# First block's expert masks and split activations produced on chip instead of through DRAM and a staging buffer

A Trainium2 kernel in raw Bass, reviewed for correctness before it was run.

## The reference

~~~python
import numpy as np
import jax
import jax.numpy as jnp
def _softmax(x, axis=-1):
    return jax.nn.softmax(x, axis=axis)
def _gelu(x):
    return jax.nn.gelu(x, approximate=True)
def _silu(x):
    return jax.nn.silu(x)
def _sigmoid(x):
    return jax.nn.sigmoid(x)
def _layernorm(x, axis=-1, eps=1e-05):
    m = jnp.mean(x, axis=axis, keepdims=True)
    v = jnp.var(x, axis=axis, keepdims=True)
    return (x - m) / jnp.sqrt(v + eps)
def _scatter_add(tgt, idx, src, axis=0):
    return tgt.at[idx].add(src)
def _segment_sum(src, seg, n):
    return jax.ops.segment_sum(src, seg, n)
kernel_name = 'mk_xattn_ffn_d1_seqx_r4_c2f571'
def setup_inputs(seed: int=0):
    np.random.seed(seed)
    _w = jnp.asarray
    def _rec_inputs():
        import jax
        import jax.numpy as jnp
        _rk = jax.random.key(seed)
        x = -0.000125 + 0.9999 * jax.random.normal(jax.random.fold_in(_rk, 1), (8, 512, 512), jnp.float32)
        _lenS = 512 - jax.random.randint(jax.random.fold_in(_rk, 7), (8,), 0, max(1, 512 // 4) + 1, jnp.int32)
        _lenS2 = 64 - jax.random.randint(jax.random.fold_in(_rk, 8), (8,), 0, max(1, 64 // 4) + 1, jnp.int32)
        _ctx_2048P = jax.random.normal(jax.random.fold_in(_rk, 11), (8, 16, 512), jnp.float32)
        _ctx_2048c = jax.random.dirichlet(jax.random.fold_in(_rk, 511), 0.3 * jnp.ones((16,), jnp.float32), (8, 64))
        _ctx_2048t = jnp.einsum('bsk,bkd->bsd', _ctx_2048c, _ctx_2048P)
        _ctx_2048t = _ctx_2048t * jax.lax.rsqrt(jnp.mean(jnp.square(_ctx_2048t)) + 1e-12) * 0.953939
        ctx_2048 = 0.00222621 + 0.99962 * (_ctx_2048t + 0.3 * jax.random.normal(jax.random.fold_in(_rk, 611), (8, 64, 512), jnp.float32))
        itok_Sx4_0_63 = jax.random.randint(jax.random.fold_in(_rk, 12), (512, 4), 0, 64, jnp.int32)
        return (x, ctx_2048, itok_Sx4_0_63)
    x, ctx_2048, itok_Sx4_0_63 = _rec_inputs()
    def _L0_xattn_setup():
        import math
        import jax, jax.numpy as jnp
        import numpy as np
        B, S, D, N, K, TOPK = (4, 1024, 512, 64, 4, 2)
        key = jax.random.key(seed)
        k0, k1, k2, k3, k4 = jax.random.split(key, 5)
        token_states = jax.random.normal(k0, (B, S, D), dtype=jnp.float32)
        set_states = jax.random.normal(k1, (B, N, D), dtype=jnp.float32)
        desc_router = jax.random.normal(k2, (N, D), dtype=jnp.float32)
        token_to_sets = jax.random.randint(k3, (S, K), 0, N)
        bound = 1.0 / math.sqrt(D)
        W_q = jax.random.uniform(k4, (D, D), jnp.float32, -bound, bound)
        b_q = jnp.zeros((D,), jnp.float32)
        return {'token_states': token_states, 'set_states': set_states, 'desc_router': desc_router, 'W_q': W_q, 'b_q': b_q, 'token_to_sets': token_to_sets}
    _L0_xattn_all = _L0_xattn_setup()
    _L0_xattn_in = {k: v for k, v in _L0_xattn_all.items() if k in ('desc_router', 'W_q', 'b_q')}
    del _L0_xattn_all
    def _L0_ffn_setup():
        import jax, jax.numpy as jnp
        import numpy as np
        B, S, H, F, E, R, K = (2, 256, 512, 1792, 8, 32, 2)
        def _gather_slot(a_all, e):
            return jnp.take_along_axis(a_all, e[:, None, None], axis=1)[:, 0]
        key = jax.random.key(seed)
        ks = jax.random.split(key, 12)
        sc = 0.02
        n = lambda k, shape, s: jax.random.normal(k, shape, dtype=jnp.float32) * s
        return {'hidden_states': n(ks[0], (B, S, H), 1.0), 'Wg': n(ks[1], (E, H), sc), 'W1': n(ks[2], (F, H), sc), 'W2': n(ks[3], (H, F), sc), 'W3': n(ks[4], (F, H), sc), 'A1': n(ks[5], (E, R, H), sc), 'B1': n(ks[6], (E, F, R), sc), 'A2': n(ks[7], (E, R, F), sc), 'B2': n(ks[8], (E, H, R), sc), 'A3': n(ks[9], (E, R, H), sc), 'B3': n(ks[10], (E, F, R), sc)}
    _L0_ffn_all = _L0_ffn_setup()
    _L0_ffn_in = {k: v for k, v in _L0_ffn_all.items() if k in ('Wg', 'W1', 'W2', 'W3', 'A1', 'B1', 'A2', 'B2', 'A3', 'B3')}
    del _L0_ffn_all
    return {'x': x, 'ctx_2048': ctx_2048, 'itok_Sx4_0_63': itok_Sx4_0_63, 'L0_xattn_desc_router': _L0_xattn_in['desc_router'], 'L0_xattn_W_q': _L0_xattn_in['W_q'], 'L0_xattn_b_q': _L0_xattn_in['b_q'], 'L0_ffn_Wg': _L0_ffn_in['Wg'], 'L0_ffn_W1': _L0_ffn_in['W1'], 'L0_ffn_W2': _L0_ffn_in['W2'], 'L0_ffn_W3': _L0_ffn_in['W3'], 'L0_ffn_A1': _L0_ffn_in['A1'], 'L0_ffn_B1': _L0_ffn_in['B1'], 'L0_ffn_A2': _L0_ffn_in['A2'], 'L0_ffn_B2': _L0_ffn_in['B2'], 'L0_ffn_A3': _L0_ffn_in['A3'], 'L0_ffn_B3': _L0_ffn_in['B3']}
def reference(x, ctx_2048, itok_Sx4_0_63, L0_xattn_desc_router, L0_xattn_W_q, L0_xattn_b_q, L0_ffn_Wg, L0_ffn_W1, L0_ffn_W2, L0_ffn_W3, L0_ffn_A1, L0_ffn_B1, L0_ffn_A2, L0_ffn_B2, L0_ffn_A3, L0_ffn_B3):
    import jax
    import jax.numpy as jnp
    def _L0_xattn_ref(token_states, set_states, desc_router, W_q, b_q, token_to_sets):
        import math
        import jax, jax.numpy as jnp
        import numpy as np
        B, S, D, N, K, TOPK = (4, 1024, 512, 64, 4, 2)
        batch, seq_len, d = token_states.shape
        num_sets = set_states.shape[1]
        scale = 1.0 / math.sqrt(d)
        q = jnp.einsum('bsd,ed->bse', token_states, W_q) + b_q
        scores = jnp.einsum('bse,ne->bsn', q, desc_router) * scale
        valid = token_to_sets >= 0
        mask = ((token_to_sets[:, :, None] == jnp.arange(num_sets)[None, None, :]) & valid[:, :, None]).any(axis=1)
        neg_inf = jnp.array(-jnp.inf, scores.dtype)
        scores = jnp.where(mask[None, :, :], scores, neg_inf)
        topk_vals, topk_idx = jax.lax.top_k(scores, TOPK)
        b_i = jnp.arange(batch)[:, None, None]
        s_i = jnp.arange(seq_len)[None, :, None]
        scores = jnp.full_like(scores, neg_inf).at[b_i, s_i, topk_idx].set(topk_vals)
        weights = jax.nn.softmax(scores, axis=-1)
        return jnp.einsum('bsn,bnd->bsd', weights, set_states)
    def _L0_ffn_ref(hidden_states, Wg, W1, W2, W3, A1, B1, A2, B2, A3, B3):
        import jax, jax.numpy as jnp
        import numpy as np
        B, S, H, F, E, R, K = (2, 256, 512, 1792, 8, 32, 2)
        def _gather_slot(a_all, e):
            return jnp.take_along_axis(a_all, e[:, None, None], axis=1)[:, 0]
        b, s, h = hidden_states.shape
        x = hidden_states.reshape(-1, h)
        nE = Wg.shape[0]
        logits = x @ Wg.T
        probs = jax.nn.softmax(logits.astype(jnp.float32), axis=-1)
        rw, sel = jax.lax.top_k(probs, K)
        rw = (rw / rw.sum(axis=-1, keepdims=True)).astype(x.dtype)
        base1 = x @ W1.T
        base3 = x @ W3.T
        a1_all = jnp.einsum('th,erh->ter', x, A1)
        a3_all = jnp.einsum('th,erh->ter', x, A3)
        out = jnp.zeros_like(x)
        for k in range(K):
            e = sel[:, k]
            mask = jax.nn.one_hot(e, nE, dtype=x.dtype)
            a1 = _gather_slot(a1_all, e)
            a3 = _gather_slot(a3_all, e)
            lora1 = jnp.einsum('ter,efr->tf', mask[:, :, None] * a1[:, None, :], B1)
            lora3 = jnp.einsum('ter,efr->tf', mask[:, :, None] * a3[:, None, :], B3)
            x1 = base1 + lora1
            x3 = base3 + lora3
            x2 = jax.nn.silu(x1) * x3
            down = x2 @ W2.T
            a2_all = jnp.einsum('tf,erf->ter', x2, A2)
            a2 = _gather_slot(a2_all, e)
            lora2 = jnp.einsum('ter,ehr->th', mask[:, :, None] * a2[:, None, :], B2)
            out = out + (down + lora2) * rw[:, k:k + 1]
        return out.reshape(b, s, h)
    x = x + _L0_xattn_ref(_layernorm(x, axis=-1), ctx_2048, L0_xattn_desc_router, L0_xattn_W_q, L0_xattn_b_q, itok_Sx4_0_63)
    x = x + _L0_ffn_ref(_layernorm(x, axis=-1), L0_ffn_Wg, L0_ffn_W1, L0_ffn_W2, L0_ffn_W3, L0_ffn_A1, L0_ffn_B1, L0_ffn_A2, L0_ffn_B2, L0_ffn_A3, L0_ffn_B3)
    return x
_drawn_inputs = setup_inputs
def setup_inputs(seed=0):
    import zlib
    import numpy as np
    out = dict(_drawn_inputs(seed))
    spreads = {'L0_xattn_b_q': (0.0, 0.1)}
    factors = {'L0_ffn_Wg': 6.432,
     'L0_ffn_A1': 8.0,
     'L0_ffn_B1': 8.0,
     'L0_ffn_A2': 8.0,
     'L0_ffn_B2': 8.0,
     'L0_ffn_A3': 8.0,
     'L0_ffn_B3': 8.0}
    for name, (base, spread) in spreads.items():
        noise = np.random.default_rng([zlib.crc32(name.encode()), seed]).standard_normal(out[name].shape)
        drawn = base * np.exp(spread * noise) if base else spread * noise
        out[name] = jnp.asarray(drawn.astype(out[name].dtype))
    for name, factor in factors.items():
        out[name] = (out[name] * factor).astype(out[name].dtype)
    return out
~~~

## The kernel before

This version passed the check below.

Parts that the change does not touch are left out, as marked.

~~~python
import concourse.bass as bass
from concourse import mybir
from contextlib import ExitStack
P = 128
B, S, H, F = 8, 512, 512, 1792
N, TOK = 64, 4
E, R = 8, 32
ER = E * R
KC = H // P
TT = S // P
FC = F // P
PAIRS = FC // 2
EPS = 1e-5
FAR = 3.0e38
SCALE = float(H) ** -0.5
MIXED = 2
PURE = B - MIXED
HALF = E // 2
NCLASS = 3
AREA = B * S
C_HOT, C_FOLD, C_RW, C_RS, C_NB, C_ID = 0, 2 * E, 3 * E, 3 * E + 2, 3 * E + 3, 3 * E + 4
TABLE = 32
UPB, DNB, LORA = 2 * KC * P, H, 2 * 2 * P
RING = 5
# ... lines 25 to 29 left out
ALU = mybir.AluOpType
ACT = mybir.ActivationFunctionType
AXIS = mybir.AxisListType
def tiles(b):
    return 2 if b < MIXED else 1
def pair_tiles(b):
    return 2 * tiles(b) + TT
DP_AT = [4]
# ... lines 38 to 45 left out
DP_LATE = dp_a(1, 0)
# ... lines 47 to 50 left out
DP_FREE_AT = [max([q + 1 for q in range(k) if dp_bank(q) == dp_bank(k)], default=0) for k in range(DP_AT[-1])]
W_FIRST = 3
W_PIECES = W_FIRST + 5 * (FC - 1) + 2
# ... lines 54 to 59 left out
W_FREE = {}
# ... lines 61 to 66 left out
W_WIDTH = (H, H, LORA, H, ER)
# ... lines 68 to 72 left out
EX = E + 1
WS = N + EX
GROUPS = ((0, 4), (4, 6), (6, 7), (7, 8))
GROUP_IN = {hi: g for g, (lo, hi) in enumerate(GROUPS[:-1])}
PAD = 8
# ... lines 78 to 88 left out
UNIT_AT = [0]
for _b in range(B):
    UNIT_AT.append(UNIT_AT[-1] + len(masked_units(_b)))
def build(nc, io, out):
    def dram(name, shape, dt=f32):
        return nc.dram_tensor(name, shape, dt, kind="Internal").ap()
# ... lines 95 to 99 left out
    with ExitStack() as ctx:
        def sb(name, shape, dt=f32, at=ctx):
            return at.enter_context(nc.sbuf_tensor(name, shape, dt))
        def pair(name, shape, dt=f32):
            return [sb(f"{name}{j}", shape, dt) for j in range(2)]
        def sem(name):
            return ctx.enter_context(nc.semaphore(name))
        def bank(name):
            return ctx.enter_context(nc.psum_tensor(name, [P, 512], f32))
        ident = sb("ident", [P, P])
        A_sel = sb("A_sel", [P, 2, 2, KC, 2, P], f32r)
        B2_sel = sb("B2_sel", [P, 2, 2, H], f32r)
        upb, upl = [sb("upb0", [P, 2, 2, H], f32r)], [sb("upl0", [P, 2, 2, 2, P], f32r)]
        up_nat, dn_nat = sb("up_nat", [P, UPB + LORA]), sb("dn_nat", [P, DNB + ER])
        acc, tab = [sb("acc0", [P, TT, H])], pair("tab", [P, TT, TABLE])
        xn, xs = pair("xn", [P, H]), sb("xs", [P, KC, S])
        sel_t, hot_t = sb("sel_t", [TABLE, S]), sb("hot_t", [TABLE, S], bf16)
        idx, ids = sb("idx", [P, B * TT], u32), [sb(f"ids{j}", [P, TT], u32) for j in range(2)]
        tsel = sb("tsel", [P, 2, PURE], i32)
        with ExitStack() as early:
            def fr(name, shape, dt=f32):
                return sb(name, shape, dt, early)
            iota_set, iota_exp, iota_cls = fr("iota_set", [P, N]), fr("iota_exp", [P, E]), fr("iota_cls", [P, NCLASS])
            area_at = fr("area_at", [P, NCLASS])
            tri, ones = fr("tri", [P, P]), fr("ones", [P, P])
            at_mixed = fr("at_mixed", [P, MIXED * TT])
            at_pure, pure_no = fr("at_pure", [P, PURE, TT]), fr("pure_no", [P, PURE])
            desc_nat, wg_nat, bq_nat = fr("desc_nat", [N, H]), fr("wg_nat", [E, H]), fr("bq_nat", [KC, P])
            wq_nat, bq_col, bq_wide = fr("wq_nat", [P, KC, H]), fr("bq_col", [P, KC]), fr("bq_wide", [P, KC, P])
            desc_t = fr("desc_t", [P, KC, N])
# ... lines 130 to 152 left out
            MOST = 4 * TT
# ... lines 154 to 214 left out
        wt_ready, whi, wlo = sem("wt_ready"), sem("whi"), sem("wlo")
        ab_out = sem("ab_out")
        up_out = [sem(f"up_out{j}") for j in range(2)]
        dn_out = [sem(f"dn_out{j}") for j in range(2)]
        w1_in, w3_in = [sem(f"w1_in{j}") for j in range(2)], [sem(f"w3_in{j}") for j in range(2)]
        upl_in = [sem(f"upl_in{j}") for j in range(2)]
        dn_in = [sem(f"dn_in{j}") for j in range(2)]
        as_in, bs_in = sem("as_in"), sem("bs_in")
        got, tab_in, ids_done, xr_done = sem("got"), sem("tab_in"), sem("ids_done"), sem("xr_done")
        xst_ready, xst_done = sem("xst_ready"), sem("xst_done")
        selt_ready, selt_done = sem("selt_ready"), sem("selt_done")
        x1_out, cls_zero = sem("x1_out"), sem("cls_zero")
        hot_out, rw_out, mask_in, rw_in = sem("hot_out"), sem("rw_out"), sem("mask_in"), sem("rw_in")
        xt_hi_done, xt_ready = sem("xt_hi_done"), sem("xt_ready")
        dp_ready, dp_free = sem("dp_ready"), sem("dp_free")
        am_raw, amh, am_low = sem("am_raw"), sem("amh"), sem("am_low")
        x1base, x3base, seed1, seed3 = sem("x1base"), sem("x3base"), sem("seed1"), sem("seed3")
        x1a, x1b, x3a, x3b = sem("x1a"), sem("x1b"), sem("x3a"), sem("x3b")
        silu0, silu1 = sem("silu0"), sem("silu1")
        gate, p_done, q_done, s_done = sem("gate"), sem("p_done"), sem("q_done"), sem("s_done")
        ph, qh, sh, sl = sem("ph"), sem("qh"), sem("sh"), sem("sl")
        g_prod, g_done, gh, gl = sem("g_prod"), sem("g_done"), sem("gh"), sem("gl")
        y_out = sem("y_out")
        block = ctx.enter_context(nc.Block())
        xr = io["x"].rearrange("b (i p) h -> b p i h", p=P)
        out_rows = out.rearrange("b s h -> (b s) h")
        @block.sync
        def _(sp):
# ... lines 243 to 265 left out
            def store_up(c):
                j = c % 2
                sp.wait_ge(wlo, w_up_ready(c))
                sp.dma_start(upb_scr[c, :, :], flat(upb[j][:, :, :, :]).rearrange("p m s c -> p (m s c)"))\
                  .then_inc(up_out[j], 16)
# ... lines 271 to 273 left out
            def store_dn(c):
                j = c % 2
                sp.wait_ge(wlo, w_dn_ready(c))
                sp.dma_start(dnb_scr[c, :, :].rearrange("p (s c) -> p s c", s=2), flat(dnb[j][:, :, :]))\
                  .then_inc(dn_out[j], 16)
# ... lines 279 to 341 left out
                    load_x(b + RING)
            sp.wait_ge(x1_out, 16 * B)
            for m, name in enumerate(("A1", "A3")):
                sp.dma_start(row[3][:, m * 2:(m + 1) * 2, :],
                             io[name].rearrange("e r h -> (e r) h").rearrange("(a p) h -> p a h", p=P))\
                  .then_inc(a_in, 16)
            for k in range(KC):
                sp.dma_start(b2_nat(k).rearrange("p (e r) -> p e r", e=E),
                             io["B2"][:, k * P:(k + 1) * P, :].rearrange("e p r -> p e r")).then_inc(b2_in, 16)
            sp.wait_ge(wt_ready, W_FIRST)
            load_up_nat(1)
            sp.wait_ge(small_lo, 6)
            sp.wait_ge(got, 16 * TT)
            for x in range(2):
                sp.dma_start(a_scr[x, :, :], flat(A_sel[:, x, :, :, :, :]).rearrange("p m k s c -> p (m k s c)"))\
                  .then_inc(ab_out, 16)
                sp.dma_start(b2_scr[x, :, :], flat(B2_sel[:, x, :, :]).rearrange("p s c -> p (s c)"))\
                  .then_inc(ab_out, 16)
            store_up(0)
            for c in range(FC):
                if c < FC - 1:
                    if c + 2 < FC:
                        sp.wait_ge(wt_ready, w_piece(c, 2) + 1)
                        load_up_nat(c + 2)
                    store_up(c + 1)
# ... lines 367 to 389 left out
        def _(pool):
            def scatter_rows(g):
# ... lines 392 to 395 left out
                for k in range(first, first + n):
                    pool.indirect_dma_start(
                        out=cls_scr[:, :], out_offset=bass.IndirectOffsetOnAxis(ap=pos_u[:, k:k + 1], axis=0),
                        in_=tbl[:, k, :], in_offset=None).then_inc(scat, 16)
            def gather_tables(b):
                if b >= 2:
# ... lines 402 to 408 left out
                        in_offset=bass.IndirectOffsetOnAxis(ap=idx[:, k:k + 1], axis=0)).then_inc(tab_in, 16)
            def gather_rows(b):
                pool.wait_ge(ids_done, b + 1)
                if b >= 2:
                    pool.wait_ge(y_out, 16 * TT * (b - 1))
                if b == 0:
                    pool.wait_ge(x1_out, 16 * B)
                for i in range(TT):
                    pool.indirect_dma_start(
                        out=acc[b % 2][:, i, :], out_offset=None, in_=x1_scr[:, :],
                        in_offset=bass.IndirectOffsetOnAxis(ap=ids[b % 2][:, i:i + 1], axis=0)).then_inc(got, 16)
            def load_masks(b):
                pool.wait_ge(hot_out, 16 * (b + 1))
                if b >= 2:
                    pool.wait_ge(g_done, 2 * (b - 1))
                for s in range(2):
                    for t in range(2):
                        at = (s * E + t * HALF) if b < MIXED else (2 * E + s * HALF)
                        if t < tiles(b):
                            src = hot_scr[b, at:at + HALF, :]
                            pool.dma_start(mask[b % 2][:, s, t, :],
                                           src.unsqueeze(1).to_broadcast([HALF, R, S])).then_inc(mask_in, 16)
            def store_table(b):
                pool.wait_ge(selt_done, 2 * b + 2)
                pool.dma_start(hot_scr[b, :, :], hot_t[0:3 * E, :]).then_inc(hot_out, 16)
                pool.dma_start(rw_scr[b, :, :], sel_t[C_RW:C_RW + 2, :]).then_inc(rw_out, 16)
            def load_rw(b):
                pool.wait_ge(rw_out, 16 * (b + 1))
                if b:
                    pool.wait_ge(gate, 2 * FC * b)
                for s in range(2):
                    pool.dma_start(rw[:, s, :], rw_scr[b, s, :].partition_broadcast(P)).then_inc(rw_in, 16)
            def scatter_out(b):
                pool.wait_ge(ids_done, b + 1)
                for i in range(TT):
                    pool.wait_ge(dp_free, dp_o(b, PAIRS - 1, i) + 1)
                    pool.indirect_dma_start(
                        out=out_rows, out_offset=bass.IndirectOffsetOnAxis(ap=ids[b % 2][:, i:i + 1], axis=0),
                        in_=acc[b % 2][:, i, :], in_offset=None).then_inc(y_out, 16)
            def ramp(t, pattern, base, by_row):
                pool.iota(t, pattern=pattern, base=base, channel_multiplier=by_row,
                          allow_small_or_imprecise_dtypes=True).then_inc(consts, 1)
            pool.memset(ident[:, :], 0.0).then_inc(consts, 1)
            pool.memset(ones[:, :], 1.0).then_inc(consts, 1)
            pool.wait_ge(consts, 2)
            pool.affine_select(out=ident[:, :], in_=ident[:, :], compare_op=ALU.not_equal, fill=1.0,
                               base=0, pattern=[[-1, P]], channel_multiplier=1).then_inc(consts, 1)
            pool.memset(w_score[:, :, :], 0.0).then_inc(consts, 1)
            pool.memset(tri[:, :], 1.0).then_inc(consts, 1)
# ... lines 458 to 460 left out
            pool.affine_select(out=tri[:, :], in_=tri[:, :], compare_op=ALU.is_ge, fill=0.0,
                               base=-1, pattern=[[1, P]], channel_multiplier=-1).then_inc(consts, 1)
            pool.memset(zeros[:, :], 0.0).then_inc(order_z, 1)
            ramp(iota_exp[:, :], [[1, E]], 0, 0)
            ramp(iota_cls[:, :], [[1, NCLASS]], 0, 0)
            ramp(area_at[:, :], [[AREA, NCLASS]], 0, 0)
            ramp(tbl[:, :, C_ID], [[P, B * TT]], 0, 1)
            ramp(at_mixed[:, :], [[P, MIXED * TT]], 0, 1)
            ramp(at_pure[:, :, :], [[S, PURE], [P, TT]], 0, 1)
            ramp(pure_no[:, :], [[1, PURE]], 0, 0)
            pool.memset(tbl[:, :, C_ID + 1:TABLE], 0.0).then_inc(consts, 1)
            pool.memset(m2[:, 0, :], 0.0).then_inc(consts, 1)
            for t in c3 + pf:
                pool.memset(t[:, 0:PAD, :], 0.0).then_inc(consts, 1)
            for g in range(len(GROUPS)):
                scatter_rows(g)
            pool.wait_ge(scat, 16 * TT * B)
            pool.wait_ge(idx_done, 1)
            gather_tables(0)
            gather_rows(0)
            store_table(0)
            load_masks(0)
            load_rw(0)
            for b in range(B):
                if b < B - 1:
                    if b == 0:
                        pool.wait_ge(idx_done, 2)
                    gather_tables(b + 1)
                    gather_rows(b + 1)
                    store_table(b + 1)
                    load_masks(b + 1)
                    load_rw(b + 1)
                scatter_out(b)
            pool.wait_ge(y_out, 16 * TT * B)
        @block.tensor
        def _(pe):
            def product(dst, operands, start):
                for x, (lh, ll, rh, rl) in enumerate(operands):
                    for y, (lhs, rhs) in enumerate(((lh, rh), (lh, rl), (ll, rh))):
# ... lines 500 to 566 left out
            def ranks(g):
# ... lines 568 to 576 left out
                pe.matmul(dst, tri[:, :], c3[g][:, PAD:PAD + n, :], start=True, stop=False)
                pe.matmul(dst, ones[:, :], m2[:, first:first + n, :], start=False, stop=True).then_inc(rank_ready, 1)
            pe.wait_ge(consts, 3)
            pe.wait_ge(desc_in, 32)
# ... lines 581 to 635 left out
            for x in range(2):
# ... lines 637 to 640 left out
                mm.then_inc(small_t, 1)
            def piece(u, dst):
                if u == 2:
                    cols = [2 * H + m * ER + t * P for t in range(2) for m in range(2)]
# ... lines 645 to 655 left out
            def weights_at(b, c, u):
                if b or (u < 3 and c == FC - 1):
                    return
                if u == 4 and 6 <= c <= 9:
                    pe.wait_ge(xst_done, TT + c - 5)
                elif u == 4 and c in (0, 10):
                    pe.wait_ge(selt_done, 4 if c else 2)
                if W_FREE[c, u]:
                    pe.wait_ge(wlo, W_FREE[c, u])
                elif u == 0:
                    pe.wait_ge(dp_free, 3)
# ... lines 667 to 670 left out
                piece(u, w_bank(u))
            def turn_rows(b, i, dst):
                pe.wait_ge(xr_done, TT * b + (i + 1))
                for k in range(KC):
                    mm = pe.transpose(dst[:, k * P:(k + 1) * P], xn[i % 2][:, k * P:(k + 1) * P], ident[:, :])
                mm.then_inc(xst_ready, 1)
            def turn_table(b):
                pe.wait_ge(tab_in, 16 * TT * (b + 1))
                for i in range(TT):
                    mm = pe.transpose(fb[0:TABLE, i * P:(i + 1) * P], tab[b % 2][:, i, :], ident[:, :])
                mm.then_inc(selt_ready, 1)
            def base(j, m):
                return [(upb[j][:, m, 0, k * P:(k + 1) * P], upb[j][:, m, 1, k * P:(k + 1) * P],
                         xt_hi[:, k, :], xt_lo[:, k, :]) for k in range(KC)]
# ... lines 685 to 689 left out
            def dp_tile(k):
                if DP_FREE_AT[k]:
                    pe.wait_ge(dp_free, DP_FREE_AT[k])
                if DP_LATE <= k < DP_LATE + 3:
                    pe.wait_ge(wlo, W_PIECES)
                return dp[dp_bank(k)]
            def a_tile(b, t):
                dst = dp_tile(dp_a(b, t))
                m, x = t // 2, t % 2
                if b >= MIXED:
                    pe.wait_ge(as_in, 32 * (b - MIXED + 1))
                for k in range(KC):
                    if t == 0:
                        pe.wait_ge(xt_ready, b * KC + (k + 1))
                    mm = product(dst[:, :], [(A_sel[:, x, m, k, 0, :], A_sel[:, x, m, k, 1, :], xt_hi[:, k, :],
                                              xt_lo[:, k, :])], k == 0)
                mm.then_inc(dp_ready, 1)
            def down_inputs(b, g):
                for j in range(2):
                    if b:
                        pe.wait_ge(dn_in[j], 48 * ((b - 1) * PAIRS + g + 1))
                    else:
                        pe.wait_ge(wlo, w_dn_ready(2 * g + j))
                pe.wait_ge(sl, b * FC + 2 * g + 2)
            def down_g(b, g):
                k = dp_pair(b, g)
                for s, (hi, lo) in enumerate(((p_hi, p_lo), (q_hi, q_lo))):
                    for t in range(tiles(b)):
                        x = t if b < MIXED else s
                        dst = dp_tile(k)
                        product(dst[:, :], [(dnl[j][:, x, 0, :], dnl[j][:, x, 1, :], hi[j][:, :], lo[j][:, :])
                                            for j in range(2)], True).then_inc(dp_ready, 1)
                        k += 1
            def down_o(b, g, i):
# ... lines 724 to 737 left out
            def prepare_next(b, c):
                if b == B:
                    return
                if 6 <= c <= 9:
                    i = c - 6
                    pe.wait_ge(xst_done, TT * b + i)
                    if i == 0:
                        pe.wait_ge(selt_done, 2 * b)
                    if b == 1:
                        pe.wait_ge(wlo, w_dn_ready(c - 1))
                    turn_rows(b, i, fb)
                elif c == 10:
                    pe.wait_ge(xst_done, TT * b + TT)
                    if b == 1:
                        pe.wait_ge(wlo, w_dn_ready(c - 1))
                    turn_table(b)
            def chunk(b, c):
# ... lines 755 to 758 left out
                else:
                    pe.wait_ge(wlo, w_up_ready(c))
                if n:
                    pe.wait_ge(silu0, n)
                product(xA[:, :], base(j, 0), True).then_inc(x1base, 1)
                weights_at(b, c, 0)
                if b:
                    pe.wait_ge(w3_in[j], 16 * loads)
                if n:
                    pe.wait_ge(p_done, n)
                product(xB[:, :], base(j, 1), True).then_inc(x3base, 1)
                weights_at(b, c, 1)
                if c == FC - 1 and late(b):
# ... lines 772 to 777 left out
                product(xA[:, :], lora(b, j, 0, 0), False).then_inc(x1a, 1)
                product(xA2[:, :], lora(b, j, 0, 1), False).then_inc(x1b, 1)
                weights_at(b, c, 2)
                prepare_next(b + 1, c)
                pe.wait_ge(seed3, n + 1)
                product(xB[:, :], lora(b, j, 1, 0), False).then_inc(x3a, 1)
                product(xB2[:, :], lora(b, j, 1, 1), False).then_inc(x3b, 1)
                if down_in(b, c) is not None:
                    down(b, down_in(b, c))
                weights_at(b, c, 3)
                weights_at(b, c, 4)
            turn_table(0)
            for i in range(TT):
                if i == 3:
                    pe.wait_ge(xst_done, 1)
                turn_rows(0, i, turn_bank[i])
            pe.wait_ge(xst_done, TT)
            for t in range(4):
                a_tile(0, t)
            pe.wait_ge(wlo, W_FIRST)
            for dst in (xA2, xB2):
                pe.matmul(dst[:, :], A_sel[:, 0, 0, 0, 0, :], xt_hi[:, 0, :], start=True, stop=True)
            for b in range(B):
                for c in range(FC):
                    chunk(b, c)
                if b < B - 1:
                    for t in range(4):
                        a_tile(b + 1, t)
                down_inputs(b, PAIRS - 1)
                down_g(b, PAIRS - 1)
                for i in range(3):
                    down_o(b, PAIRS - 1, i)
                pe.wait_ge(gl, 2 * (b + 1))
                if b >= MIXED:
# ... lines 812 to 817 left out
        def _(act):
# ... lines 819 to 839 left out
            def take_rows(b, some):
                if b:
                    act.wait_ge(sct_ready, b)
                for i in some:
                    act.wait_ge(rows_ready, TT * b + (i + 1))
                    act.activation(xs_f[:, :, i * P:(i + 1) * P], pt[i][:, :].rearrange("p (k t) -> p k t", k=KC),
                                   ACT.Copy).then_inc(rows_done, 1)
            def take_scores(b):
                act.wait_ge(sct_ready, b + 1)
                if b:
                    act.wait_ge(tok_ready, b)
                act.activation(sc_t[:, :], p_sc[:, :], ACT.Copy).then_inc(sct_done, 1)
            def expo(b, gp, eg, ready, done, scale):
                act.wait_ge(ready, b + 1)
                act.activation(eg[:, b, :], gp[:, b, :], ACT.Exp, scale=scale).then_inc(done, 1)
            def take_weights(b):
                act.wait_ge(wdt_ready, b + 1)
                if b:
                    act.wait_ge(cwg_ready, b)
                act.activation(wd_t[:, :], p_wd[0:N, :], ACT.Copy).then_inc(wdt_done, 1)
            act.dma_start(desc_nat[:, :], io["desc"]).then_inc(desc_in, 16)
            act.dma_start(bq_nat[:, :], io["b_q"].rearrange("(k p) -> k p", p=P)).then_inc(desc_in, 16)
# ... lines 862 to 867 left out
            for k in range(KC):
                act.wait_ge(ctx_ready, k + 1)
                act.activation(ctx_t[:, k, :], pt[k][:, :], ACT.Copy).then_inc(ctx_done, 1)
            squares_a(1, range(TT))
            for b in range(B):
# ... lines 873 to 892 left out
            for u in range(4):
                x, m = u // 2, u % 2
                act.wait_ge(small_t, u + 1)
                act.activation(A_sel[:, x, m, :, 0, :], small_bank[u][:, :].rearrange("p (k c) -> p k c", k=KC),
                               ACT.Copy).then_inc(small_hi, 1)
            for x in range(2):
                act.wait_ge(small_t, 5 + x)
                act.activation(B2_sel[:, x, 0, :], small_bank[x][:, :], ACT.Copy).then_inc(small_hi, 1)
            def piece_hi(n, c, u, src):
                act.wait_ge(wt_ready, n + 1)
# ... lines 903 to 912 left out
                else:
                    dst, s = dnl[j][:, :, 0, :], src[:, 0:ER].rearrange("p (t c) -> p t c", t=2)
                act.activation(dst, s, ACT.Copy).then_inc(whi, 1)
            def weights_at(b, c, u):
                if b == 0 and (u >= 3 or c < FC - 1):
                    piece_hi(w_piece(c, u), c + 1 if u < 3 else c, u, w_bank(u))
            def normal_row(b, i):
                if i == 0:
                    act.wait_ge(got, 16 * TT * (b + 1))
                    if b:
                        act.wait_ge(dp_free, dp_a(b - 1, 3) + 1)
                if i >= 2:
                    act.wait_ge(xst_ready, TT * b + (i - 1))
                t = tab[b % 2]
                act.activation(xn[i % 2][:, :], acc[b % 2][:, i, :], ACT.Identity, bias=t[:, i, C_NB:C_NB + 1],
                               scale=t[:, i, C_RS:C_RS + 1]).then_inc(xr_done, 1)
            def take_turned(b, i, src):
                act.wait_ge(xst_ready, TT * b + (i + 1))
                if i == 0 and b:
                    act.wait_ge(xt_ready, KC * b)
                act.activation(xs[:, :, i * P:(i + 1) * P], src[:, :].rearrange("p (k t) -> p k t", k=KC), ACT.Copy)\
                   .then_inc(xst_done, 1)
            def take_table(b):
                act.wait_ge(selt_ready, b + 1)
                if b:
                    act.wait_ge(hot_out, 16 * b)
                    act.wait_ge(rw_out, 16 * b)
                act.activation(hot_t[:, :], fb[0:TABLE, :], ACT.Copy).then_inc(selt_done, 1)
                act.activation(sel_t[:, :], fb[0:TABLE, :], ACT.Copy).then_inc(selt_done, 1)
            def xt_split(b):
                for k in range(KC):
                    act.activation(xt_hi[:, k, :], xs[:, k, :], ACT.Copy).then_inc(xt_hi_done, 1)
            def masked_hi(b):
                for n, (t, m, s, x) in enumerate(masked_units(b)):
                    act.wait_ge(am_raw, UNIT_AT[b] + n + 1)
                    act.activation(am_hi[:, m, s, x, :], xn[n % 2][:, :], ACT.Copy).then_inc(amh, 1)
            def highs(b, c):
                n, j = b * FC + c, c % 2
                g = c // 2 - 1
                act.wait_ge(p_done, n + 1)
                if j == 0 and (g >= 0 or b):
                    act.wait_ge(dp_ready, dp_o(b, g, 0) if g >= 0 else DP_AT[b])
                act.activation(p_hi[j][:, :], gate0[j][:, :], ACT.Copy).then_inc(ph, 1)
                act.wait_ge(q_done, n + 1)
                act.activation(q_hi[j][:, :], gate1[j][:, :], ACT.Copy).then_inc(qh, 1)
                act.wait_ge(s_done, n + 1)
                if j == 0 and g >= 0:
                    act.wait_ge(dp_ready, dp_o(b, g, TT - 1) + 1)
                act.activation(s_hi[j][:, :], s_raw[:, :], ACT.Copy).then_inc(sh, 1)
            def prepare_next(b, c):
                if b == B:
# ... lines 964 to 973 left out
            def chunk(b, c):
                n, j = b * FC + c, c % 2
                act.wait_ge(x1base, n + 1)
                if n:
                    act.wait_ge(silu1, n)
                act.activation(xA2[:, :], xA[:, :], ACT.Copy).then_inc(seed1, 1)
                weights_at(b, c, 0)
                act.wait_ge(x3base, n + 1)
                if n:
                    act.wait_ge(q_done, n)
                act.activation(xB2[:, :], xB[:, :], ACT.Copy).then_inc(seed3, 1)
                weights_at(b, c, 1)
                if c == FC - 1:
# ... lines 987 to 992 left out
                act.wait_ge(x1a, n + 1)
                act.activation(gate0[j][:, :], xA[:, :], ACT.Silu).then_inc(silu0, 1)
                act.wait_ge(x1b, n + 1)
                act.activation(gate1[j][:, :], xA2[:, :], ACT.Silu).then_inc(silu1, 1)
                weights_at(b, c, 2)
                prepare_next(b + 1, c)
                if c != FC - 2 or not late(b):
                    highs(b, c)
                weights_at(b, c, 3)
                weights_at(b, c, 4)
            for u in range(W_FIRST):
                piece_hi(u, 0, u, small_bank[(2 + u) % 4])
            normal_row(0, 0)
            normal_row(0, 1)
            take_table(0)
            for i in range(TT):
                take_turned(0, i, turn_bank[i])
                if i < 2:
                    normal_row(0, i + 2)
            act.wait_ge(xst_done, TT)
            xt_split(0)
            masked_hi(0)
            for b in range(B):
                for c in range(FC):
                    chunk(b, c)
                if b < B - 1:
                    masked_hi(b + 1)
                for x in range(2):
                    act.wait_ge(g_done, 2 * b + (x + 1))
                    act.activation(p_hi[x][:, :], g_acc[:, 0, x, :], ACT.Copy).then_inc(gh, 1)
        @block.vector
        def _(v):
            count = [0]
# ... lines 1026 to 1031 left out
            def allowed_sets():
# ... lines 1033 to 1041 left out
                link(v.tensor_scalar(penalty[:, :, :], member[:, :, :], 1.0, FAR, ALU.subtract, ALU.mult))
            def variance(b, mean, ssq, vv, nt, at, ve):
                link(v.scalar_tensor_tensor(nt[:, b, :], mean, -1.0, mean, ALU.mult, ALU.mult))
                v.wait_ge(sq, at)
                link(v.scalar_tensor_tensor(vv[:, b, :], ssq[:, b, :], 1.0 / H, nt[:, b, :], ALU.mult, ALU.add))
                v.tensor_scalar(vv[:, b, :], vv[:, b, :], EPS, None, ALU.add).then_inc(ve, 1)
            def newton(b, vv, nt, rs, done):
                v.wait_ge(done, b + 1)
# ... lines 1050 to 1057 left out
            def best_sets(b):
# ... lines 1059 to 1066 left out
                link(ins)
                v.tensor_tensor(gp_a[:, b, :], top_a[:, :, 1], top_a[:, :, 0], ALU.subtract).then_inc(gap_a, 1)
                for i in range(TT):
                    ins = v.max_index(ix_a[:, i, :], top_a[:, i, :], sc[:, i, :])
# ... lines 1071 to 1236 left out
            def small_lo_part(u):
# ... lines 1238 to 1242 left out
                else:
                    h, lo, src = B2_sel[:, u - 4, 0, :], B2_sel[:, u - 4, 1, :], small_bank[u - 4][:, :]
                v.tensor_tensor(lo, src, h.bitcast(f32), ALU.subtract).then_inc(small_lo, 1)
            def piece_lo(n, c, u, src):
                v.wait_ge(whi, n + 1)
# ... lines 1248 to 1257 left out
                else:
                    h, lo = dnl[j][:, :, 0, :], dnl[j][:, :, 1, :]
                    s = src[:, 0:ER].rearrange("p (t c) -> p t c", t=2)
                v.tensor_tensor(lo, s, h.bitcast(f32), ALU.subtract).then_inc(wlo, 1)
            def weights_at(b, c, u):
                if b == 0 and (u >= 3 or c < FC - 1):
                    piece_lo(w_piece(c, u), c + 1 if u < 3 else c, u, w_bank(u))
            def take_ids(b):
                v.wait_ge(tab_in, 16 * TT * (b + 1))
                if b >= 2:
                    v.wait_ge(y_out, 16 * TT * (b - 1))
                v.tensor_copy(ids[b % 2][:, :], tab[b % 2][:, :, C_ID]).then_inc(ids_done, 1)
            def xt_low(b, k):
                v.wait_ge(xt_hi_done, b * KC + (k + 1))
                v.tensor_tensor(xt_lo[:, k, :], xs[:, k, :], xt_hi[:, k, :].bitcast(f32), ALU.subtract)\
                 .then_inc(xt_ready, 1)
            def masked(b):
                units = masked_units(b)
                def ends(n):
                    return n + 1 == len(units) or units[n + 1][0] != units[n][0]
                def low(n):
                    t, m, s, x = units[n]
                    v.wait_ge(amh, UNIT_AT[b] + n + 1)
                    ins = v.tensor_tensor(am_lo[:, m, s, x, :], xn[n % 2][:, :], am_hi[:, m, s, x, :].bitcast(f32),
                                          ALU.subtract)
                    ins.then_inc(dp_free if ends(n) else am_low, 1)
                v.wait_ge(mask_in, 16 * sum(2 * tiles(x) for x in range(b + 1)))
                for n, (t, m, s, x) in enumerate(units):
                    v.wait_ge(dp_ready, dp_a(b, t) + 1)
                    if n >= 2 and ends(n - 2):
                        v.wait_ge(dp_free, dp_a(b, units[n - 2][0]) + 1)
                    elif n >= 2:
                        v.wait_ge(am_low, 4 * b + n // 2)
                    v.tensor_tensor(xn[n % 2][:, :], dp[dp_bank(dp_a(b, t))][:, :], mask[b % 2][:, s, x, :], ALU.mult)\
                     .then_inc(am_raw, 1)
                    if n:
                        low(n - 1)
                low(len(units) - 1)
            def g_cell(b, x):
# ... lines 1297 to 1311 left out
            def lows(b, c):
# ... lines 1313 to 1317 left out
                v.wait_ge(sh, n + 1)
                v.tensor_tensor(s_lo[j][:, :], s_raw[:, :], s_hi[j][:, :].bitcast(f32), ALU.subtract).then_inc(sl, 1)
            def chunk(b, c):
                n, j = b * FC + c, c % 2
# ... lines 1322 to 1337 left out
                if c == 0:
                    v.wait_ge(rw_in, 32 * (b + 1))
                v.tensor_tensor(gate0[j][:, :], gate0[j][:, :], rw[:, 0, :], ALU.mult).then_inc(gate, 1)
                v.wait_ge(gate, 2 * n + 1)
# ... lines 1342 to 1347 left out
                v.wait_ge(x3b, n + 1)
                v.tensor_tensor(gate1[j][:, :], xB2[:, :], gate1[j][:, :], ALU.mult).then_inc(q_done, 1)
                v.wait_ge(p_done, n + 1)
                v.wait_ge(q_done, n + 1)
# ... lines 1352 to 1357 left out
                if c != FC - 2 or not late(b):
                    lows(b, c)
                weights_at(b, c, 3)
                weights_at(b, c, 4)
                if c == 2 and b < B - 1:
                    take_ids(b + 1)
            for u in range(6):
                small_lo_part(u)
            for u in range(W_FIRST):
                piece_lo(u, 0, u, small_bank[(2 + u) % 4])
            plan_pure()
            take_ids(0)
            for k in range(KC):
                xt_low(0, k)
            masked(0)
            for b in range(B):
                for c in range(FC):
                    chunk(b, c)
                if b < B - 1:
                    masked(b + 1)
                g_adds(b, PAIRS - 1)
                v.wait_ge(mask_in, 16 * sum(2 * tiles(x) for x in range(b + 1)))
                v.wait_ge(dp_free, dp_o(b, PAIRS - 1, 0))
                for x in range(2 * tiles(b)):
                    s, t = (x // 2, x % 2) if b < MIXED else (x, 0)
                    v.tensor_tensor(g_cell(b, x), g_cell(b, x), mask[b % 2][:, s, t, :], ALU.mult)\
                     .then_inc(g_prod if b < MIXED else g_done, 1)
                if b < MIXED:
                    v.wait_ge(g_prod, 4 * (b + 1))
                    for t in range(2):
                        v.tensor_tensor(g_acc[:, 0, t, :], g_acc[:, 0, t, :], g_acc[:, 1, t, :], ALU.add)\
                         .then_inc(g_done, 1)
                for x in range(2):
                    v.wait_ge(gh, 2 * b + (x + 1))
# ... lines 1392 to 1395 left out
_INS = {"x": "x", "ctx_2048": "ctx", "itok_Sx4_0_63": "tok", "L0_xattn_desc_router": "desc", "L0_xattn_W_q": "W_q",
# ... lines 1397 to 1399 left out
def kernel(**inputs):
# ... lines 1401 to 1406 left out
    for name, short in _INS.items():
        a = _np.ascontiguousarray(inputs[name])
        arrays[f"in_{name}"] = a
        io[short] = nc.dram_tensor(f"in_{name}", a.shape, _mybir.dt.from_np(a.dtype), kind="ExternalInput").ap()
    out = nc.dram_tensor("out_0", (B, S, H), _mybir.dt.float32, kind="ExternalOutput").ap()
# ... lines 1412 to 1415 left out
~~~

## The change

For block 0 the routing masks no longer go out to `hot_scr` and back. A 0/1 matrix `spread`, built once on the Pool engine, is multiplied with `hot_t` on the tensor engine, and the vector engine copies the four products into `mask[0]`. Those four matmuls also stand in for the dummy matmuls that primed `xA2` and `xB2`. The high and low halves of block 0's transposed rows are taken straight from the transpose banks, without `xs`, and the semaphore counts of later blocks are shifted to match.

~~~diff
--- before.py
+++ after.py
@@ -113,8 +113,9 @@
         up_nat, dn_nat = sb("up_nat", [P, UPB + LORA]), sb("dn_nat", [P, DNB + ER])
         acc, tab = [sb("acc0", [P, TT, H])], pair("tab", [P, TT, TABLE])
         xn, xs = pair("xn", [P, H]), sb("xs", [P, KC, S])
         sel_t, hot_t = sb("sel_t", [TABLE, S]), sb("hot_t", [TABLE, S], bf16)
+        spread = sb("spread", [2 * E, 4, P], bf16)
         idx, ids = sb("idx", [P, B * TT], u32), [sb(f"ids{j}", [P, TT], u32) for j in range(2)]
         tsel = sb("tsel", [P, 2, PURE], i32)
         with ExitStack() as early:
             def fr(name, shape, dt=f32):
@@ -223,8 +224,9 @@
         got, tab_in, ids_done, xr_done = sem("got"), sem("tab_in"), sem("ids_done"), sem("xr_done")
         xst_ready, xst_done = sem("xst_ready"), sem("xst_done")
         selt_ready, selt_done = sem("selt_ready"), sem("selt_done")
         x1_out, cls_zero = sem("x1_out"), sem("cls_zero")
+        spread_made, mask_made, mask_taken = sem("spread_made"), sem("mask_made"), sem("mask_taken")
         hot_out, rw_out, mask_in, rw_in = sem("hot_out"), sem("rw_out"), sem("mask_in"), sem("rw_in")
         xt_hi_done, xt_ready = sem("xt_hi_done"), sem("xt_ready")
         dp_ready, dp_free = sem("dp_ready"), sem("dp_free")
         am_raw, amh, am_low = sem("am_raw"), sem("amh"), sem("am_low")
@@ -350,9 +352,9 @@
                              io["B2"][:, k * P:(k + 1) * P, :].rearrange("e p r -> p e r")).then_inc(b2_in, 16)
             sp.wait_ge(wt_ready, W_FIRST)
             load_up_nat(1)
             sp.wait_ge(small_lo, 6)
-            sp.wait_ge(got, 16 * TT)
+            sp.wait_ge(rw_in, 32)
             for x in range(2):
                 sp.dma_start(a_scr[x, :, :], flat(A_sel[:, x, :, :, :, :]).rearrange("p m k s c -> p (m k s c)"))\
                   .then_inc(ab_out, 16)
                 sp.dma_start(b2_scr[x, :, :], flat(B2_sel[:, x, :, :]).rearrange("p s c -> p (s c)"))\
@@ -417,9 +419,9 @@
                     pool.indirect_dma_start(
                         out=acc[b % 2][:, i, :], out_offset=None, in_=x1_scr[:, :],
                         in_offset=bass.IndirectOffsetOnAxis(ap=ids[b % 2][:, i:i + 1], axis=0)).then_inc(got, 16)
             def load_masks(b):
-                pool.wait_ge(hot_out, 16 * (b + 1))
+                pool.wait_ge(hot_out, 16 * b)
                 if b >= 2:
                     pool.wait_ge(g_done, 2 * (b - 1))
                 for s in range(2):
                     for t in range(2):
@@ -429,9 +431,10 @@
                             pool.dma_start(mask[b % 2][:, s, t, :],
                                            src.unsqueeze(1).to_broadcast([HALF, R, S])).then_inc(mask_in, 16)
             def store_table(b):
                 pool.wait_ge(selt_done, 2 * b + 2)
-                pool.dma_start(hot_scr[b, :, :], hot_t[0:3 * E, :]).then_inc(hot_out, 16)
+                if b:
+                    pool.dma_start(hot_scr[b, :, :], hot_t[0:3 * E, :]).then_inc(hot_out, 16)
                 pool.dma_start(rw_scr[b, :, :], sel_t[C_RW:C_RW + 2, :]).then_inc(rw_out, 16)
             def load_rw(b):
                 pool.wait_ge(rw_out, 16 * (b + 1))
                 if b:
@@ -471,16 +474,22 @@
             pool.memset(tbl[:, :, C_ID + 1:TABLE], 0.0).then_inc(consts, 1)
             pool.memset(m2[:, 0, :], 0.0).then_inc(consts, 1)
             for t in c3 + pf:
                 pool.memset(t[:, 0:PAD, :], 0.0).then_inc(consts, 1)
+            pool.memset(spread[:, :, :], 1.0).then_inc(spread_made, 1)
+            pool.wait_ge(spread_made, 1)
+            pool.affine_select(out=spread[:, :, :], in_=spread[:, :, :], compare_op=ALU.is_ge, fill=0.0,
+                               base=0, pattern=[[P, 4], [1, P]], channel_multiplier=-R).then_inc(spread_made, 1)
+            pool.wait_ge(spread_made, 2)
+            pool.affine_select(out=spread[:, :, :], in_=spread[:, :, :], compare_op=ALU.is_ge, fill=0.0,
+                               base=R - 1, pattern=[[-P, 4], [-1, P]], channel_multiplier=R).then_inc(spread_made, 1)
             for g in range(len(GROUPS)):
                 scatter_rows(g)
             pool.wait_ge(scat, 16 * TT * B)
             pool.wait_ge(idx_done, 1)
             gather_tables(0)
             gather_rows(0)
             store_table(0)
-            load_masks(0)
             load_rw(0)
             for b in range(B):
                 if b < B - 1:
                     if b == 0:
@@ -699,9 +708,9 @@
                 if b >= MIXED:
                     pe.wait_ge(as_in, 32 * (b - MIXED + 1))
                 for k in range(KC):
                     if t == 0:
-                        pe.wait_ge(xt_ready, b * KC + (k + 1))
+                        pe.wait_ge(xt_ready, b * KC + (k + 1) if b else TT)
                     mm = product(dst[:, :], [(A_sel[:, x, m, k, 0, :], A_sel[:, x, m, k, 1, :], xt_hi[:, k, :],
                                               xt_lo[:, k, :])], k == 0)
                 mm.then_inc(dp_ready, 1)
             def down_inputs(b, g):
@@ -786,18 +795,21 @@
                     down(b, down_in(b, c))
                 weights_at(b, c, 3)
                 weights_at(b, c, 4)
             turn_table(0)
+            pe.wait_ge(spread_made, 3)
+            pe.wait_ge(selt_done, 1)
+            pe.wait_ge(wlo, W_FIRST)
+            for x in range(4):
+                pe.matmul(small_bank[x][:, :], spread[:, x, :], hot_t[0:2 * E, :], start=True, stop=True)\
+                  .then_inc(mask_made, 1)
             for i in range(TT):
                 if i == 3:
-                    pe.wait_ge(xst_done, 1)
+                    pe.wait_ge(xt_ready, 1)
                 turn_rows(0, i, turn_bank[i])
-            pe.wait_ge(xst_done, TT)
             for t in range(4):
                 a_tile(0, t)
-            pe.wait_ge(wlo, W_FIRST)
-            for dst in (xA2, xB2):
-                pe.matmul(dst[:, :], A_sel[:, 0, 0, 0, 0, :], xt_hi[:, 0, :], start=True, stop=True)
+            pe.wait_ge(mask_taken, 4)
             for b in range(B):
                 for c in range(FC):
                     chunk(b, c)
                 if b < B - 1:
@@ -934,10 +946,12 @@
                    .then_inc(xst_done, 1)
             def take_table(b):
                 act.wait_ge(selt_ready, b + 1)
                 if b:
-                    act.wait_ge(hot_out, 16 * b)
+                    act.wait_ge(mask_made, 4)
                     act.wait_ge(rw_out, 16 * b)
+                if b >= 2:
+                    act.wait_ge(hot_out, 16 * (b - 1))
                 act.activation(hot_t[:, :], fb[0:TABLE, :], ACT.Copy).then_inc(selt_done, 1)
                 act.activation(sel_t[:, :], fb[0:TABLE, :], ACT.Copy).then_inc(selt_done, 1)
             def xt_split(b):
                 for k in range(KC):
@@ -1001,17 +1015,17 @@
                 weights_at(b, c, 3)
                 weights_at(b, c, 4)
             for u in range(W_FIRST):
                 piece_hi(u, 0, u, small_bank[(2 + u) % 4])
+            take_table(0)
             normal_row(0, 0)
             normal_row(0, 1)
-            take_table(0)
             for i in range(TT):
-                take_turned(0, i, turn_bank[i])
+                act.wait_ge(xst_ready, i + 1)
+                act.activation(xt_hi[:, :, i * P:(i + 1) * P], turn_bank[i][:, :].rearrange("p (k t) -> p k t", k=KC),
+                               ACT.Copy).then_inc(xst_done, 1)
                 if i < 2:
                     normal_row(0, i + 2)
-            act.wait_ge(xst_done, TT)
-            xt_split(0)
             masked_hi(0)
             for b in range(B):
                 for c in range(FC):
                     chunk(b, c)
@@ -1267,9 +1281,9 @@
                 if b >= 2:
                     v.wait_ge(y_out, 16 * TT * (b - 1))
                 v.tensor_copy(ids[b % 2][:, :], tab[b % 2][:, :, C_ID]).then_inc(ids_done, 1)
             def xt_low(b, k):
-                v.wait_ge(xt_hi_done, b * KC + (k + 1))
+                v.wait_ge(xt_hi_done, (b - 1) * KC + (k + 1))
                 v.tensor_tensor(xt_lo[:, k, :], xs[:, k, :], xt_hi[:, k, :].bitcast(f32), ALU.subtract)\
                  .then_inc(xt_ready, 1)
             def masked(b):
                 units = masked_units(b)
@@ -1280,9 +1294,10 @@
                     v.wait_ge(amh, UNIT_AT[b] + n + 1)
                     ins = v.tensor_tensor(am_lo[:, m, s, x, :], xn[n % 2][:, :], am_hi[:, m, s, x, :].bitcast(f32),
                                           ALU.subtract)
                     ins.then_inc(dp_free if ends(n) else am_low, 1)
-                v.wait_ge(mask_in, 16 * sum(2 * tiles(x) for x in range(b + 1)))
+                if b:
+                    v.wait_ge(mask_in, 16 * sum(2 * tiles(x) for x in range(1, b + 1)))
                 for n, (t, m, s, x) in enumerate(units):
                     v.wait_ge(dp_ready, dp_a(b, t) + 1)
                     if n >= 2 and ends(n - 2):
                         v.wait_ge(dp_free, dp_a(b, units[n - 2][0]) + 1)
@@ -1366,18 +1381,26 @@
             for u in range(W_FIRST):
                 piece_lo(u, 0, u, small_bank[(2 + u) % 4])
             plan_pure()
             take_ids(0)
-            for k in range(KC):
-                xt_low(0, k)
+            for x in range(4):
+                v.wait_ge(mask_made, x + 1)
+                v.tensor_copy(mask[0][:, x // 2, x % 2, :], small_bank[x][:, :]).then_inc(mask_taken, 1)
+            for i in range(TT):
+                v.wait_ge(xst_done, i + 1)
+                at = (slice(None), slice(None), slice(i * P, (i + 1) * P))
+                v.tensor_tensor(xt_lo[at], turn_bank[i][:, :].rearrange("p (k t) -> p k t", k=KC),
+                                xt_hi[at].bitcast(f32), ALU.subtract).then_inc(xt_ready, 1)
+            v.wait_ge(mask_taken, 4)
             masked(0)
             for b in range(B):
                 for c in range(FC):
                     chunk(b, c)
                 if b < B - 1:
                     masked(b + 1)
                 g_adds(b, PAIRS - 1)
-                v.wait_ge(mask_in, 16 * sum(2 * tiles(x) for x in range(b + 1)))
+                if b:
+                    v.wait_ge(mask_in, 16 * sum(2 * tiles(x) for x in range(1, b + 1)))
                 v.wait_ge(dp_free, dp_o(b, PAIRS - 1, 0))
                 for x in range(2 * tiles(b)):
                     s, t = (x // 2, x % 2) if b < MIXED else (x, 0)
                     v.tensor_tensor(g_cell(b, x), g_cell(b, x), mask[b % 2][:, s, t, :], ALU.mult)\
~~~

## The check

The check is the build for the chip, then a run in the instruction-level simulator with its race detector on. The run must end, and the outputs must be finite and agree with the reference within bounds. The ways it can end:

A. it passes
B. a data race: two accesses to the same memory (SBUF, PSUM or DRAM) that nothing orders, a PSUM bank conflict among them
C. a semaphore race: a wait that different increments can meet, or an increment or clear that is not ordered with a wait and can change what the wait sees
D. deadlock or hang: instructions wait on each other for ever, whether the build finds the cycle, the simulator stops, or the run times out
E. NaN or inf turns up in an output or on the way
F. wrong values: finite, but they differ from the reference by more than the check allows
G. a read of memory that was never written or still holds another tile's data, or an access out of bounds
H. the build refuses the kernel: no space, an operand or instruction that the hardware rules do not allow, or a check of the builder such as low-precision accumulation
I. the chip stops the program with an error

## The review, before the run

**Mask contents.** The two `affine_select` calls keep `spread[k, x, p]` where 32k <= 128x + p <= 32k + 31, that is k = 4x + p//32. The old load used row `s*E + t*HALF`, which is 4x for x = 2s + t, with each row repeated over R = 32 partitions. `mask[0][:, x // 2, x % 2, :]` agrees. Each output sums one nonzero term of 0/1 values, so it is exact. Operands are [16,128] and [16,512], both bf16 from partition 0, and the output is one bank.

**`spread` and `hot_t`.** Pool waits on its own `spread_made` between the three writes, and PE waits for 3. PE waits `selt_done` 1, which is the `hot_t` copy because it is issued before `sel_t`. The next overwrite is `take_table(1)`, which waits `mask_made` 4. For b >= 2 it waits `hot_out` 16*(b-1), covering stores 1 to b-1.

**Small banks.** `pe.wait_ge(wlo, W_FIRST)` follows both readers of the pieces in banks 2, 3 and 0. It also follows the B2 reads of bank 1, since `small_lo_part` precedes `piece_lo` on the vector engine. `pe.wait_ge(mask_taken, 4)` protects the banks until the copies are done.

**Written bits.** Dropping the dummy matmuls is safe only if `small_bank` includes `xA2` and `xB2`; that definition is not shown. The old code gated its dummies on `wlo`. Only three turn banks appear to exist: the wait at i == 3 moves from `xst_done` 1 to `xt_ready` 1, which fits `turn_bank[3]` reusing bank 0. Three dp banks, `fb` and four gate banks make eight. By the Trainium skill's PSUM page, a start matmul over 128 partitions and 512 columns leaves every bit set, as the old dummy did.

**Turn banks.** ACT reads bank i, then the vector engine reads it after `xst_done` i+1. PE rewrites bank 0 after `xt_ready` 1. `a_tile(0, 0)` waits `xt_ready` TT, which replaces the removed `xst_done` wait and also covers `xt_hi`. The subtraction has one PSUM input, with matching [128,4,128] views.

**Counts.** Block 0 still adds 4 to `xst_done` and 4 to `xt_ready` (TT = KC = 4), so `b * KC + (k + 1)` holds later. `xt_hi_done` gets nothing in block 0, and `(b - 1) * KC` accounts for that. `mask_in` starts at block 1 in both waits and in the DMAs. `hot_out` needs 16*b in `load_masks(b)`, and the stores start at 1.

**Deadlock.** PE `turn_table(0)` needs only `tab_in`. ACT now runs `take_table(0)` before `normal_row`, so `selt_done` does not depend on rows. PE's mask matmuls need `wlo` 3, already issued by the vector engine. The vector copies precede its `xst_done` waits, and PE issues the masks before the transposes. SP's `rw_in` 32 depends on `take_table(0)` and `load_rw(0)`, neither of which needs SP's later stores. `load_rw(1)` waits for `gate`, so 32 means block 0 only.

**Reused SBUF.** `mask`, `xt_hi` and `xt_lo` probably lie over the `early` region. `xt_hi` and `xt_lo` writes follow `got`, hence `ids_done` and `x1_out`. The `mask[0]` copy does not follow `got`, but `tab_in` covers the scatters. The chain `x1_out` → `a_in` → `small_t` → `small_hi` covers the x1 stores, and PE and ACT order covers the rest. Against `plan_pure` on the same vector engine only program order and its internal `link` waits stand. Elsewhere the kernel waits even on same-engine reuse (`act.wait_ge(silu1, n)`). An unlinked last read overlapping `mask[0]` is the remaining hole, and it is narrow.

**Own-engine read.** `v.wait_ge(mask_taken, 4)` precedes `masked(0)`. The reload of `mask[0]` for block 2 waits `g_done` 2.

**Space.** `spread` adds 1 KiB per partition. A rough sum of the visible and inferred buffers is about 205 KiB of the roughly 208 usable in the Trainium skill's SBUF size table, which is tight but within.

Least trusted: the `mask[0]` copy over recycled early memory, together with the unseen identity of `small_bank`.

A 86%, B 5%, C 1%, D 2%, E 0.5%, F 2%, G 0.5%, H 2.5%, I 0.5%

Forecast: A

## The result

The version passed the check. It also gave the right result on a Trainium2 chip.

## Which parts matter

Each of these was run through the same check:

- the change without its part at lines 354 to 433 (from `sp.wait_ge(got, 16 * TT)`) of the kernel before: passed the check
- the change without its part at lines 703 to 940 (from `pe.wait_ge(xt_ready, b * KC + (k + 1))`) of the kernel before: deadlocked ("DeadlockException: Deadlock detected! / simulate(): machine quiescent with 60 timeline(s) still parked — deadlock: /   core 0 I-13906: parked on SemWait { wait: SyncWait { sync_type: semaphore, id: 200, ant_name: Some("am_raw"), wait_mode: sem_ge_imm, wait_value: Some(1), wait_reg: None }, receive_overhead_ns: 8 }")
- the change without its part at lines 1284 to 1379 (from `v.wait_ge(mask_in, 16 * sum(2 * tiles(x) for x in range(b + 1)))`) of the kernel before: was refused by the build ("ValueError: I-17418: sem-ge-imm wait on semaphore #196 (xt_hi_done) compares with -3, which the hardware reads as unsigned 4294967293. A wait value must be between 0 and 2147483647. /   line 1427, in kernel: r = _run(nc, [arrays], core_ids=[0])")

## Why

The change holds because the new producers, the new consumers and every shifted count moved together. Two of the runs with a part left out show that coupling, and a third shows where it is loose.

**Masks come before rows on PE.** On the vector engine the loop with `v.wait_ge(mask_made, x + 1)` stands before the `xt_lo` loop and before `masked(0)`. On PE the four mask matmuls stand before `turn_rows`, whose fourth trip waits `xt_ready` 1.

Leaving out the part from line 703 to 940 takes away every increment of `mask_made`. The vector engine then stops at `mask_made` 1, ahead of `masked(0)`. ACT reaches `masked_hi(0)`, whose first wait is `am_raw` 1 (`UNIT_AT[0]` is 0), and `masked(0)` is what would raise it. The report names exactly that wait.

Placing the mask matmuls after the row loop would close a similar circle (not run). PE would wait for `xt_ready` 1, while the vector engine, earlier in its own order, waited for `mask_made`.

**Shifted counts.**
- `xt_split(0)` is gone, so `xt_low(b, k)` waits `(b - 1) * KC + (k + 1)`, which is 1 for the first call of block 1. With the old call `xt_low(0, k)` put back, the first value is (0 - 1) * 4 + 1 = -3. The build refused that value.
- `mask_in` starts with block 1. Its four DMAs give 64, and both waits sum `range(1, b + 1)`, also 64 there.
- `hot_out` rises once per block from block 1, so `load_masks(b)` waits `16 * b`. Keeping `16 * (b + 1)` alone would stop Pool at `load_masks(1)`, since the second store comes later in its order (not run).

The run without lines 354 to 433 put the wait and the block 0 store back together, and it passed. It also restored `sp.wait_ge(got, 16 * TT)`, so that combination passes without `rw_in` 32 on SP.

**Rows straight from PSUM.** Trip i fills columns i*128 to i*128+127 of all four k planes. `a_tile(0, 0)` needs all 512 columns even at k = 0, so its wait is `TT` for block 0. The old `k + 1` would let the first product start with a quarter of `xt_lo` written (not run alone).

Each bank is read by ACT first and by the vector engine after `xst_done` i+1, so the two do not read one bank at once. `pe.wait_ge(xt_ready, 1)` at the fourth trip, and `xt_ready` 4 before the first product of `a_tile(0, 0)`, hold PE off until the second reader is done with `turn_bank[0]` and then with all four trips. `xs` was a plain fp32 copy, so dropping it leaves the high and low halves unchanged.

**Banks of the masks.** `pe.wait_ge(wlo, W_FIRST)` stands before the mask matmuls, and `pe.wait_ge(mask_taken, 4)` before the chunks. `v.wait_ge(mask_taken, 4)` separates the copies from `masked(0)`.

**Table buffer.** PE reads `hot_t` after `selt_done` 1, which is the `hot_t` copy because it is issued before `sel_t`. `take_table(1)` waits `mask_made` 4 before overwriting it. Swapping the two activations would expose unwritten bytes (not run).

**Not settled.** The definitions of `small_bank` and `turn_bank` are left out above. So it is not shown which earlier bank the fourth turn shares, if any. Nor is it shown whether the mask matmuls, or earlier PE writes, leave the written-bits of `xA2` and `xB2` set for the seeded accumulation. Whether `mask[0]` lies over early buffers is not shown either; the check reported no race there.

## On a chip

The Trainium skill's PSUM page says that written-bits persist across kernels and that wrong accumulation raises no error. The run on a Trainium2 chip gave the right result, which answers for that run. No run with other starting bits is shown.

## The review in hindsight

The forecast of A was right. The deciding steps were the counts ("`xt_hi_done` gets nothing in block 0, and `(b - 1) * KC` accounts for that") and the order in "Deadlock" ("The vector copies precede its `xst_done` waits, and PE issues the masks before the transposes"). The build refusal at -3 and the deadlock at `am_raw` touch exactly these two.

One argument there carries less than it seems to. The review leans on ACT running `take_table(0)` before `normal_row`. By the printed lines `normal_row(0, 0)` and `normal_row(0, 1)` need only `got`. That follows from `take_ids(0)`, which stands before the vector engine's mask copies. The old order would therefore not have closed a cycle; the move affects when the masks start.

The identity of the reused turn bank was inferred from a wait, and the review hedged it as "appear". The bank definitions are left out, so that could not be checked further.

## What to carry to other kernels

When the first trip of a loop gets its own producer, recount every semaphore the old producer raised and remove the old first-trip call with it. Here the shifted formula gave -3 for the call that should have gone, and the build refused it. Then place the new producer and its consumer in each engine's program order: with the PE part left out, the consumer's wait blocked everything behind it, and the report named a wait on a different engine.
